# A change to a kernel

A Trainium2 kernel in Tile. Each change is traced through the code before it is run; then its result is given, and at the end why.

## The inputs

From the reference program:

~~~python
kernel_name = 'mk_prb_d1_jaxref_r4_db5d02'
~~~

The reference program's inputs, by name, type and shape:

~~~text
L0_attn_x: float32 [2, 2048, 256]
L0_attn_time_decay: float32 [256]
L0_attn_time_mix_k: float32 [1, 1, 256]
L0_attn_time_mix_v: float32 [1, 1, 256]
L0_attn_time_mix_r: float32 [1, 1, 256]
L0_attn_Wk: float32 [256, 256]
L0_attn_Wv: float32 [256, 256]
L0_attn_Wr: float32 [256, 256]
L0_attn_Wo: float32 [256, 256]
L0_attn_ln_g: float32 [256]
L0_attn_ln_b: float32 [256]
L0_ffn_W1: float32 [8, 256, 1024]
L0_ffn_b1: float32 [8, 1024]
L0_ffn_W2: float32 [8, 1024, 256]
L0_ffn_b2: float32 [8, 256]
L0_ffn_Wr: float32 [256, 8]
L0_ffn_br: float32 [8]
~~~

## The kernel

This version passes the check below. Parts that the changes do not touch are left out, as marked.

~~~python
from contextlib import ExitStack
import concourse.bass as bass
import concourse.tile as tile
from concourse import mybir
from concourse.bass import ts
from concourse.masks import make_identity
from concourse._compat import with_exitstack
F32 = mybir.dt.float32
BF16 = mybir.dt.bfloat16
F16 = mybir.dt.float16
I32 = mybir.dt.int32
AF = mybir.ActivationFunctionType
ALU = mybir.AluOpType
AX = mybir.AxisListType
PSUM = bass.MemoryType.PSUM
DRAM = bass.MemoryType.DRAM
SP = mybir.EngineType.SP
LN_EPS = 1e-5
DEN_EPS = 1e-8
FLT_MAX = 3.4028234663852886e38
@with_exitstack
def rwkv_moe_block(
    ctx: ExitStack,
    tc: tile.TileContext,
    x: bass.AP,
    time_decay: bass.AP,
    time_mix_k: bass.AP,
    time_mix_v: bass.AP,
    time_mix_r: bass.AP,
    wkT: bass.AP,
    wvT: bass.AP,
    wrT: bass.AP,
    woT: bass.AP,
    ln_g: bass.AP,
    ln_b: bass.AP,
    w1: bass.AP,
    b1: bass.AP,
    w2: bass.AP,
    b2: bass.AP,
    w_router: bass.AP,
    b_router: bass.AP,
    out: bass.AP,
):
    nc = tc.nc
    P = 128
    B, T, C = x.shape
    E, _, H = w1.shape
    K = 2
    NC = C // P
    NH = H // P
    TB = 512
    NS = TB // P
    NTOK = B * T
    NB = NTOK // TB
    BPS = T // TB
    NT = NTOK // P
    NTRI, NHALF, NPAIR, NRARE = 5, 2, 27, 11
    NWHOLE = NTRI - NHALF
    HP = P // 2
    U0 = 3 * NTRI
    NU = U0 + 2 * NPAIR + NRARE
    W3 = NPAIR + NRARE
    NW = W3 + NTRI
    NFULL = -((P * (3 * NTRI) + (E - 1) * (2 * P - 1) - K * NTOK) // (2 * P))
    assert (E, NT) == (8, 32)
    ROW = C + 4
    HT = NT // 2
    EW = 32
# ... lines 69 to 72 left out
    const = ctx.enter_context(tc.tile_pool(name="const", bufs=1))
    dram = ctx.enter_context(tc.tile_pool(name="dram", bufs=1, space=DRAM))
    small = ctx.enter_context(tc.tile_pool(name="small", bufs=2))
    w1_own = ctx.enter_context(tc.tile_pool(name="w1_own", bufs=1))
    kvr_pool = ctx.enter_context(tc.tile_pool(name="kvr", bufs=NB // 2))
    ps_h = ctx.enter_context(tc.tile_pool(name="ps_h", bufs=2, space=PSUM))
    ps_y = ctx.enter_context(tc.tile_pool(name="ps_y", bufs=2, space=PSUM))
    ps_a = ctx.enter_context(tc.tile_pool(name="ps_a", bufs=2, space=PSUM))
    ps_t = ctx.enter_context(tc.tile_pool(name="ps_t", bufs=2, space=PSUM))
    table = dram.tile([NTOK, ROW], F32, name="table")
    acc = dram.tile([NTOK + 3 * P, C], F32, name="acc")
    rare = dram.tile([NTOK + P, C], F32, name="rare")
# ... lines 85 to 87 left out
    mixes = projecting.enter_context(tc.tile_pool(name="mixes", bufs=6))
    routing = ctx.enter_context(ExitStack())
    xa_pool = routing.enter_context(tc.tile_pool(name="xa", bufs=1))
    rout = routing.enter_context(tc.tile_pool(name="rout", bufs=1))
    fronts = routing.enter_context(ExitStack())
    rpool = fronts.enter_context(tc.tile_pool(name="rpool", bufs=2, side="right"))
    order = ctx.enter_context(tc.manual_schedule())
    xts = []
    def load_x(b):
        t = rpool.tile([P, NS, C], F32, tag="x", bufs=NB - 1, name=f"x_{b}")
        if b:
            nc.sync.dma_start(t, x_t[:, ts(b, NS), :])
        else:
            for i in range(NS):
                (nc.sync, nc.scalar)[i % 2].dma_start(t[:, i, :], x_t[:, i, :])
        xts.append(t)
    load_x(0)
    br_bc = const.tile([P, E], F32, name="br_bc")
    nc.vector.memset(br_bc, 0.0)
    NV = 6
    rows = rpool.tile([NV * NC, P], F32, bufs=1, name="rows")
    b1_rows = rpool.tile([E * NH, P], F32, bufs=1, name="b1_rows")
# ... lines 110 to 119 left out
    def load_w():
        nm, src = next(sources)
        t = const.tile([P, NC, C], F32, name=nm)
        nc.sync.dma_start(t, src.rearrange("(c p) o -> p c o", p=P))
        attn_w.append(t)
# ... lines 125 to 128 left out
    early = rpool.tile([P, 1], F32, bufs=1, name="early")
# ... lines 130 to 134 left out
    wr_sb = const.tile([P, NC, EW], F32, name="wr_sb")
    nc.gpsimd.memset(wr_sb, 0.0)
    nc.sync.dma_start(wr_sb[:, :, 0:E], w_router.rearrange("(c p) e -> p c e", p=P))
    nc.sync.dma_start(br_bc, b_router.rearrange("(a e) -> a e", a=1).to_broadcast([P, E]))
# ... lines 139 to 142 left out
    ident = const.tile([P, P], F32, name="ident")
    make_identity(nc, ident)
    idle = rpool.tile([P, TB], BF16, bufs=1, name="idle")
    nc.vector.memset(idle, 0.0)
    xaTs = [None] * NB
    xaTs[0] = xa_pool.tile([P, NC, TB + 1], F32, name="xaT_0")
    nc.gpsimd.memset(xaTs[0][:, :, 0:1], 0.0)
    power = rout.tile([P, HT], F32, name="power")
    nc.vector.memset(power, -0.5)
    place = rout.tile([P, 2], F32, name="place")
    nc.gpsimd.iota(
        place, [[NPAIR, 2]], base=0, channel_multiplier=1, allow_small_or_imprecise_dtypes=True
    )
    CH = 8
    def ramp(nm, n):
        t = rout.tile([P, n, 2], F16, name=nm)
        nc.gpsimd.iota(
            t, [[1, n], [0, 2]], base=0, channel_multiplier=0,
            allow_small_or_imprecise_dtypes=True,
        )
        return t
    lo_iota, hi_iota = ramp("lo_iota", P), ramp("hi_iota", NU)
    at_pair = rout.tile([P, 1], F32, name="at_pair")
    at_unit = place[:, 1:2]
    wlim = rout.tile([P, 2 * E], F32, name="wlim")
    nc.vector.memset(wlim, 1.0)
    nc.vector.memset(wlim[:, E - 1 : E], float(1 - E))
    offs = rout.tile([P, 2], F32, name="offs")
    nc.vector.memset(offs, 0.0)
    held = rout.tile([P, 4, 2 * E], F32, name="held")
    nc.vector.memset(held, 0.0)
    prio = rout.tile([P, NT, E], F32, name="prio")
    for e in range(E):
        nc.vector.memset(prio[:, :, e : e + 1], float(E - e))
    den_eps = const.tile([P, 1], F32, name="den_eps")
    nc.vector.memset(den_eps, DEN_EPS)
    ones = const.tile([P, P], BF16, name="ones")
    nc.vector.memset(ones, 1.0)
    restart = rout.tile([P, E, NT], F32, name="restart")
    nc.vector.memset(restart, 1.0)
    nc.vector.memset(restart[:, :, 0:1], 0.0)
    restart5 = rout.tile([P, 5, E], F32, name="restart5")
    nc.vector.memset(restart5, 1.0)
    nc.vector.memset(restart5[:, :, 0:1], 0.0)
    rr_all = rout.tile([P, NT], F32, name="rr_all")
    ve_all = rout.tile([P, NT], F32, name="ve_all")
    rw = rout.tile([P, NT, ROW - C], F32, name="rw")
    sd2 = rw[:, :, 3]
    sps = [ps_y.tile([P, HT, EW], F32, tag="py", name=f"sp{h}") for h in range(2)]
    rrs, mrrs = [None] * NB, [None] * NB
    def mk(nm, shape):
        return rpool.tile(shape, F32, bufs=1, name=nm)
    NORMED = (0, 1, 4, 5, 6, 7)
    def stats(b):
        st, mv = mk(f"st_{b}", [P, NS, 6]), mk(f"mv_{b}", [P, NS, 2])
        mean, var = mv[:, :, 0], mv[:, :, 1]
        at = ts(b, NS)
        rrs[b] = rr_all[:, at]
        w, mrr = mk(f"w_{b}", [P, NS]), None
        for half in ((0, 1), (2, 3)) if b == 0 else (range(NS),):
            for i in half:
                nc.vector.bn_stats(st[:, i, :], xts[b][:, i, :])
            for i in half:
                nc.vector.bn_aggr(mv[:, i, :], st[:, i, :])
            g = slice(half[0], half[-1] + 1)
            nc.gpsimd.tensor_scalar(
                w[:, g], var[:, g], 1.0 + LN_EPS, LN_EPS * LN_EPS, ALU.mult, ALU.add
            )
            nc.gpsimd.tensor_tensor(rrs[b][:, g], w[:, g], power[:, g], ALU.pow)
        if b not in NORMED:
            less_mean, mrr = mk(f"less_mean_{b}", [P, NS]), mk(f"mrr_{b}", [P, NS])
            nc.gpsimd.tensor_scalar(less_mean, mean, -1.0, 0.0, ALU.mult, ALU.add)
            nc.gpsimd.tensor_tensor(mrr, less_mean, rrs[b], ALU.mult)
        nc.gpsimd.tensor_scalar(ve_all[:, at], var, LN_EPS, 0.0, ALU.add, ALU.add)
        mrrs[b] = (mean, mrr)
    def divisors(half):
        at = slice(half * HT, (half + 1) * HT)
        nc.gpsimd.tensor_tensor(rs[:, at], ve_all[:, at], power, ALU.pow)
    def undivided():
        inv_rr = rt("inv_rr", (P, NT))
        nc.vector.reciprocal(inv_rr, rr_all)
        nc.vector.tensor_tensor(sd2, rs, inv_rr, ALU.mult)
    x2s = [None] * NB
    def normed(b):
        xt = xts[b]
        mean, mrr = mrrs[b]
        x2 = x2s[b] = rpool.tile([P, NS, C], F32, tag="x2", bufs=3, name=f"x2_{b}")
# ... lines 230 to 240 left out
    def follow(b):
        if b > 0 and b % BPS:
            nc.gpsimd.tensor_copy(xaTs[b][:, :, 0:1], xaTs[b - 1][:, :, TB : TB + 1])
        elif b > 0:
            nc.gpsimd.memset(xaTs[b][:, :, 0:1], 0.0)
    x2Ts = [None] * NB
    def turned(b):
        x2 = x2s[b]
        x2T = x2Ts[b] = rpool.tile([P, NC, TB], F32, tag="x2T", name=f"x2T_{b}")
        if b:
            xaTs[b] = xa_pool.tile([P, NC, TB + 1], F32, name=f"xaT_{b}")
        xaT = xaTs[b]
        tps = []
        if b == 0:
            m = mixes.tile([P, NC, TB], F32, tag="mix", name="mix0_0")
            nc.vector.tensor_tensor(m[:, :, 0], vecs(5), vecs(1), ALU.mult)
            blends[0].append(m)
        for c in range(NC):
            tp = ps_t.tile([P, TB], F32, tag="pt", name=f"tp_{b}_{c}")
# ... lines 260 to 284 left out
    def turned_on():
        for c in range(NC):
            nc.vector.tensor_copy(x2Ts[0][:, c, :], first_tps[c])
    blends = [[] for _ in range(NB)]
    s8s = [None] * NB
    def scored(b):
        p8 = ps_a.tile([P, P], F32, tag="pa", name=f"p8_{b}")
        for c in range(NC):
            for t in range(NS):
                nc.tensor.matmul(
                    p8[t * EW : (t + 1) * EW, :], wr_sb[:, c, :], x2Ts[b][:, c, ts(t, P)],
                    start=(c == 0), stop=(c == NC - 1), skip_group_check=True,
                    tile_position=(0, t * EW),
                )
        s8s[b] = rpool.tile([P, P], F32, tag="s8", name=f"s8_{b}")
        nc.scalar.copy(s8s[b], p8)
    def routed(b):
        i = b * NS % HT
        sp = sps[b * NS // HT][:, i : i + NS, :]
        nc.tensor.transpose(sp.rearrange("p t e -> p (t e)"), s8s[b], ident)
    BY_DX = (1, 2)
    ahead = []
    def parts(b, i):
        m = mixes.tile([P, NC, TB], F32, tag="mix", name=f"mix{i}_{b}")
        for c in range(NC):
            nc.scalar.activation(
                m[:, c, :], xaTs[b][:, c, 0:TB], AF.Copy, scale=unmixed[:, i, c : c + 1]
            )
            if c == NC - 1:
                ahead.append(m)
            yield
    def weighted(b, i):
        for _ in parts(b, i):
            pass
    def preparer():
        for b in range(max(BY_DX) + 1, NB):
            for i in range(3):
                yield from parts(b, i)
    preparing = preparer()
    def blender():
        for b in range(NB):
            now, last = xaTs[b][:, :, 1 : TB + 1], xaTs[b][:, :, 0:TB]
            if b in BY_DX:
                dx = rpool.tile([P, NC, TB], F32, tag="dx", bufs=1, name=f"dx_{b}")
                nc.vector.tensor_tensor(dx, now, last, ALU.subtract)
            for i in range(3) if b else (1, 2):
                if b in BY_DX:
                    m = mixes.tile([P, NC, TB], F32, tag="mix", name=f"mix{i}_{b}")
# ... lines 333 to 346 left out
    def mix(n):
        for _ in range(n):
            next(blending)
    kvr = [None] * NB
    NFIRST, WITHOUT = 9, (16, 17)
    def pieces():
        done = 0
        for b in range(NB):
            pool = kvr_pool if b < NB // 2 else kvr_late
            kvr[b] = pool.tile([P, 3, NC, TB], F32, tag="kvr", name=f"kvr_{b}")
            for i, (w, f, sign) in enumerate(
                ((wk_sb, AF.Exp, 1.0), (wv_sb, AF.Copy, 1.0), (wrr_sb, AF.Exp, -1.0))
            ):
                for o in range(NC):
                    m = blends[b][i]
                    p = ps_a.tile([P, TB], F32, tag="pa", name=f"p{i}_{b}_{o}")
# ... lines 363 to 372 left out
    def some(n):
        for _ in range(n):
            next(projected)
    def rt(nm, shape=(P, NT, E), dtype=F32, tag=None):
        return rout.tile(list(shape), dtype, tag=tag or nm, name=nm)
# ... lines 378 to 381 left out
    hot = rt("hot", (P, NT, E), BF16)
    def bt(ap, n=NT):
        return ap.unsqueeze(2).to_broadcast([P, n, E])
    def be(ap):
        return ap.unsqueeze(2).to_broadcast([P, E, NT])
    def first_best(s, m, top, h):
        nc.vector.tensor_reduce(m, s, AX.X, ALU.max)
        nc.vector.tensor_tensor(cand, s, bt(m), ALU.is_equal)
        nc.vector.tensor_tensor(cand, cand, prio, ALU.mult)
        nc.vector.tensor_reduce(top, cand, AX.X, ALU.max)
        nc.vector.tensor_tensor(h, cand, bt(top), ALU.is_equal)
# ... lines 393 to 410 left out
    warm = ps_h.tile([P, TB], F32, tag="ph", name="warm")
    def keep_warm(n):
        for _ in range(n):
            nc.tensor.matmul(warm, idle[:, 0:P], idle, start=True, stop=True)
    keep_warm(13)
    stats(0)
    normed(0)
    colp = ps_t.tile([P, NV * NC], F32, tag="pt", name="colp")
    nc.tensor.transpose(colp, rows, ident[: NV * NC, : NV * NC])
    cols = const.tile([P, NV * NC], F32, name="cols")
    nc.scalar.copy(cols, colp)
    b1_cols = const.tile([P, E * NH], F32, name="b1_cols")
    b1cols = dram.tile([E, P, NH], F32, name="b1cols")
    def vecs(i):
        return cols[:, i * NC : (i + 1) * NC]
    def vec(i, c):
        return cols[:, i * NC + c : i * NC + c + 1]
    td = const.tile([P, NC], F32, name="td")
    unmixed = const.tile([P, 3, NC], F32, name="unmixed")
# ... lines 430 to 432 left out
    first_by = const.tile([P, 2, NC], F32, name="first_by")
    nc.vector.tensor_tensor(first_by[:, 0, :], vecs(4), vecs(1), ALU.mult)
    nc.vector.tensor_tensor(first_by[:, 1, :], vecs(4), unmixed[:, 0, :], ALU.mult)
    turned(0)
    stats(1)
    upper = const.tile([P, P], BF16, name="upper")
    nc.gpsimd.memset(upper, 1.0)
    nc.gpsimd.affine_select(
        out=upper, in_=upper, compare_op=ALU.is_gt, fill=0.0, base=0,
        pattern=[[1, P]], channel_multiplier=-1,
    )
    token = rout.tile([P, NT], F16, name="token")
    for i in range(2):
        nc.gpsimd.iota(
            token[:, i * HT : (i + 1) * HT], [[P, HT]], base=(-NTOK // 2, 1)[i],
            channel_multiplier=1, allow_small_or_imprecise_dtypes=True,
        )
    rest_row = rout.tile([P, NU], F32, name="rest_row")
    at = 0
    for n, size in ((NTRI, 3), (NPAIR, 2), (NRARE, 1)):
        nc.gpsimd.iota(
            rest_row[:, at : at + n * size].rearrange("p (a b) -> p a b", b=size),
            [[0, n], [P, size]],
            base=NTOK, channel_multiplier=1, allow_small_or_imprecise_dtypes=True,
        )
        at += n * size
    less = rout.tile([P, NU], F32, name="less")
    nc.gpsimd.tensor_scalar(less, rest_row, float(-NTOK // 2), 0.0, ALU.add, ALU.add)
    zero = rpool.tile([P, C], F32, bufs=1, name="zero")
    nc.gpsimd.memset(zero, 0.0)
    keep_warm(2)
    some(2)
# ... lines 465 to 468 left out
    some(2)
    turned(1)
    follow(1)
    nc.scalar.activation(td, vecs(0), AF.Exp)
# ... lines 473 to 480 left out
    mix(1)
    turned(2)
    follow(2)
    some(1)
# ... lines 485 to 536 left out
    b1p = ps_t.tile([P, E * NH], F32, tag="pt", name="b1p")
# ... lines 538 to 548 left out
    kvr_late = ctx.enter_context(tc.tile_pool(name="kvr_late", bufs=NB // 2, side="right"))
    some(6)
    pre = ps_t.tile([P, 2, E * NT], F32, tag="pt", name="pre")
    hot_e = hot.rearrange("p t e -> p e t")
    for i, m in ((1, ones), (0, upper)):
        nc.tensor.matmul(
            pre[:, i, :].rearrange("p (e t) -> p e t", e=E), m, hot_e, start=True, stop=True
        )
    diff = rt("diff", (P, NT))
    nc.gpsimd.tensor_tensor(diff, m2, m1, ALU.subtract)
    e2 = rt("e2", (P, NT))
    nc.scalar.activation(e2, diff, AF.Exp)
    tot = rt("tot", (P, NT))
    nc.gpsimd.tensor_scalar(tot, e2, 1.0, 0.0, ALU.add, ALU.add)
    mix(3)
    some(4)
# ... lines 565 to 572 left out
    rank_flat = rank.rearrange("p e t -> p (e t)")
    nc.vector.tensor_tensor(rank_flat, cum_flat, pre[:, 1, :], ALU.subtract)
    nc.vector.tensor_scalar(ni[:, 1, :], ni[:, 0, :], 8, None, ALU.logical_shift_right)
    nc.vector.tensor_scalar(ni[:, 2, :], ni[:, 0, :], 2 * P - 1, None, ALU.bitwise_and)
    nc.vector.tensor_tensor(rank_flat, rank_flat, pre[:, 0, :], ALU.add)
    vv, rem = rt("vv", (P, E)), rt("rem", (P, E))
    nc.vector.tensor_copy(rem, ni[:, 2, :])
    nc.vector.tensor_copy(vv, ni[:, 1, :])
    fhs = rt("fhs", (P, 5, E))
    over, odd = rt("over", (P, E)), rt("odd", (P, E))
    nc.vector.tensor_scalar(over, rem, float(P + 1), None, ALU.is_ge)
    g1 = rt("g1", (P, NT))
    nc.vector.scalar_tensor_tensor(odd, rem, 1.0, over, ALU.is_ge, ALU.subtract)
    nc.vector.reciprocal(g1, tot)
    wish, short, upto = rt("wish", (P, E)), rt("short", (P, E)), rt("upto", (P, 3, E))
    nc.vector.scalar_tensor_tensor(wish, vv, 1.0, odd, ALU.is_ge, ALU.mult)
    pr = rt("pr", (P, E))
    nc.vector.tensor_tensor(pr, vv, over, ALU.add)
    nc.vector.scalar_tensor_tensor(short, rem, float(HP), wish, ALU.is_le, ALU.mult)
    three = rt("three", (P, E))
    nc.vector.scalar_tensor_tensor(three, odd, -64.0, pr, ALU.mult, ALU.add)
    first = restart5[:, 0, :]
    nc.vector.tensor_tensor_scan(upto[:, 0, :], first, short, 0.0, ALU.mult, ALU.add)
    nc.vector.tensor_scalar(three, three, 3.0, None, ALU.is_ge)
    own_h, own_w = rt("own_h", (P, E)), rt("own_w", (P, E))
    nc.vector.scalar_tensor_tensor(
        own_h, upto[:, 0, :], float(NHALF), short, ALU.is_le, ALU.mult
    )
    nc.vector.tensor_tensor_scan(upto[:, 2, :], first, three, 0.0, ALU.mult, ALU.add)
    used = rt("used", (P, 2))
    nc.vector.tensor_scalar(
        used[:, 0:1], upto[:, 0, E - 1 : E], float(NHALF), -1.0, ALU.min, ALU.mult
    )
    nc.vector.tensor_tensor(wish, wish, own_h, ALU.subtract)
    nc.vector.tensor_tensor(fhs[:, 2, :], odd, own_h, ALU.subtract)
    nc.vector.tensor_tensor_scan(upto[:, 1, :], first, wish, 0.0, ALU.mult, ALU.add)
    nc.vector.tensor_tensor(pr, pr, own_h, ALU.subtract)
    nc.vector.tensor_scalar(
        used[:, 1:2], upto[:, 1, E - 1 : E], float(NWHOLE), -1.0, ALU.min, ALU.mult
    )
    nc.vector.scalar_tensor_tensor(
        own_w, upto[:, 1, :], float(NWHOLE), wish, ALU.is_le, ALU.mult
    )
    lim3 = rt("lim3", (P, 3))
    nc.vector.tensor_scalar(
        lim3[:, 0:1], used[:, 1:2], float(2 - NWHOLE), None, ALU.is_ge
    )
    nc.vector.tensor_tensor(fhs[:, 2, :], fhs[:, 2, :], own_w, ALU.subtract)
    nc.vector.tensor_tensor(pr, pr, own_w, ALU.subtract)
    nc.vector.tensor_scalar(
        lim3[:, 1:2], used[:, 1:2], lim3[:, 0:1], float(NWHOLE), ALU.subtract, ALU.add
    )
    got = rt("got", (P, 3, E))
    nc.vector.scalar_tensor_tensor(
        got[:, 0, :], upto[:, 2, :], lim3[:, 0:1], three, ALU.is_le, ALU.mult
    )
    nc.vector.tensor_scalar(
        lim3[:, 2:3], lim3[:, 1:2], used[:, 0:1], float(NHALF), ALU.add, ALU.add
    )
    nc.vector.scalar_tensor_tensor(
        got[:, 1, :], upto[:, 2, :], lim3[:, 1:2], three, ALU.is_le, ALU.mult
    )
    nc.vector.tensor_tensor(own_w, own_w, got[:, 0, :], ALU.add)
    nc.vector.scalar_tensor_tensor(
        got[:, 2, :], upto[:, 2, :], lim3[:, 2:3], three, ALU.is_le, ALU.mult
    )
    nc.vector.tensor_tensor(fhs[:, 3, :], own_w, got[:, 1, :], ALU.add)
    nc.vector.tensor_tensor(own_h, own_h, got[:, 1, :], ALU.subtract)
    nc.vector.tensor_tensor(fhs[:, 1, :], got[:, 2, :], over, ALU.is_lt)
    nc.vector.scalar_tensor_tensor(
        got[:, 0, :], got[:, 0, :], 2.0, got[:, 2, :], ALU.mult, ALU.add
    )
    nc.vector.tensor_tensor(fhs[:, 4, :], own_h, got[:, 2, :], ALU.add)
    nc.vector.tensor_tensor(pr, pr, fhs[:, 1, :], ALU.subtract)
    nc.vector.tensor_tensor(fhs[:, 0, :], pr, got[:, 0, :], ALU.subtract)
    fcum = rt("fcum", (P, 5, E))
    nc.vector.tensor_tensor_scan(
        fcum.rearrange("p a e -> p (a e)"), restart5.rearrange("p a e -> p (a e)"),
        fhs.rearrange("p a e -> p (a e)"), 0.0, ALU.mult, ALU.add,
    )
    thr = rt("thr", (P, E))
    nc.vector.tensor_scalar(thr, fhs[:, 0, :], float(2 * P), None, ALU.mult)
    fbef = rt("fbef", (P, 5, E))
    nc.vector.tensor_tensor(fbef, fcum, fhs, ALU.subtract)
    full = fcum[:, 0, E - 1 : E]
    pairs = rt("pairs", (P, 1))
    nc.vector.tensor_tensor(pairs, full, fcum[:, 1, E - 1 : E], ALU.add)
    base_t, base_o = rt("base_t", (P, E)), rt("base_o", (P, E))
    nc.vector.tensor_scalar(
        base_t, fbef[:, 3, :], float(3 * P), float(-U0 * P), ALU.mult, ALU.add
    )
    nc.vector.tensor_scalar(
        base_o, fbef[:, 4, :], float(3 * P), float((3 * NWHOLE - U0) * P), ALU.mult, ALU.add
    )
    base_h = rt("base_h", (P, E))
    nc.vector.scalar_tensor_tensor(
        base_h, fbef[:, 1, :], full, fhs[:, 1, :], ALU.add, ALU.mult
    )
    pairs_p = rt("pairs_p", (P, 1))
    nc.vector.tensor_scalar(pairs_p, pairs, float(P), None, ALU.mult)
    at_s = rt("at_s", (P, E))
    nc.vector.tensor_scalar(at_s, fbef[:, 2, :], pairs, float(P), ALU.add, ALU.mult)
    nc.vector.scalar_tensor_tensor(base_t, fhs[:, 3, :], 1.0, base_t, ALU.is_ge, ALU.mult)
    nc.vector.tensor_tensor(base_o, base_o, fhs[:, 4, :], ALU.mult)
    base_s = rt("base_s", (P, E))
    nc.vector.tensor_scalar(base_s, at_s, float(NPAIR * P), pairs_p, ALU.min, ALU.max)
    nc.vector.scalar_tensor_tensor(
        base_t, base_h, float(2 * P), base_t, ALU.mult, ALU.add
    )
    nc.vector.tensor_tensor(base_s, base_s, at_s, ALU.add)
    base_f = rt("base_f", (P, E))
    nc.vector.tensor_scalar(
        base_f, fbef[:, 0, :], float(2 * P), float(U0 * P), ALU.mult, ALU.add
    )
    nc.vector.tensor_tensor(base_s, base_s, fhs[:, 2, :], ALU.mult)
    nc.vector.tensor_tensor(base_t, base_t, base_o, ALU.add)
    delta = rt("delta", (P, E))
    nc.vector.scalar_tensor_tensor(
        delta, fcum[:, 0, :], float(-2 * P), base_t, ALU.mult, ALU.add
    )
    nc.vector.tensor_tensor(delta, delta, base_s, ALU.add)
    some(1)
    pos = rt("pos", (P, E, NT), tag="cand")
    nc.vector.tensor_tensor(pos, rank, be(thr), ALU.is_ge)
    nc.vector.tensor_tensor(pos, pos, be(delta), ALU.mult)
    nc.vector.tensor_tensor(pos, pos, rank, ALU.add)
# ... lines 699 to 701 left out
    some(1)
    nc.gpsimd.tensor_tensor(rw[:, :, 2], e2, g1, ALU.mult)
    nc.gpsimd.tensor_tensor(rw[:, :, 1], g1, rw[:, :, 2], ALU.subtract)
    nc.sync.dma_start(table_t[:, :, C:ROW], rw)
    posk = rt("posk", (P, K, NT))
    for k, h in enumerate((hot1, hot2)):
        at = rt(f"at{k}", tag=("score", "rest")[k])
        nc.vector.tensor_tensor(at, pos_t, h, ALU.mult)
        nc.vector.tensor_reduce(posk[:, k, :], at, AX.X, ALU.add)
    posi = rt("posi", (P, K * NT), I32)
    nc.vector.tensor_copy(posi, posk.rearrange("p k t -> p (k t)"))
    half = rt("half", (P, 2, K * NT), I32)
    nc.vector.tensor_scalar(half[:, 0, :], posi, P - 1, None, ALU.bitwise_and)
    nc.vector.tensor_scalar(half[:, 1, :], posi, 7, None, ALU.logical_shift_right)
    lohi = rt("lohi", (P, 2, K * NT), F16)
    nc.vector.tensor_copy(lohi, half)
# ... lines 718 to 720 left out
    whose_i = const.tile([P, NW], I32, name="whose_i")
    rarely = const.tile([P, 1], I32, name="rarely")
    mine = const.tile([P, NW], F32, name="mine")
    whose = ps_t.tile([P, NW], F32, tag="pt", name="whose")
    def experts_of_places():
        nc.vector.tensor_scalar(
            at_pair, place[:, 0:1], 0.5, NPAIR / 2, ALU.mult, ALU.add
        )
        nc.vector.tensor_copy(offs[:, 1:2], full)
        nc.vector.tensor_tensor(at_pair, at_pair, place[:, 0:1], ALU.min)
        lim = rt("lim", (P, 2, E))
        nc.vector.tensor_tensor(
            lim, fcum[:, 0:2, :], offs.unsqueeze(2).to_broadcast([P, 2, E]), ALU.add
        )
        nc.vector.scalar_tensor_tensor(
            held[:, 0, :], lim.rearrange("p a e -> p (a e)"), at_pair, wlim,
            ALU.is_le, ALU.mult,
        )
        before_s = rt("before_s", (P, 1))
        nc.vector.tensor_scalar(before_s, pairs, float(NPAIR), pairs, ALU.max, ALU.add)
        nth = rt("nth", (P, 1))
        nc.vector.tensor_tensor(nth, at_unit, before_s, ALU.subtract)
        nc.vector.tensor_scalar(held[:, 1, 0:E], fcum[:, 2, :], nth, None, ALU.is_le)
        nc.vector.tensor_scalar(
            held[:, 2:4, 0:E], fcum[:, 3:5, :], place[:, 0:1], None, ALU.is_le
        )
        by = rt("by", (P, 4))
        nc.vector.tensor_reduce(by, held, AX.X, ALU.add)
        paired = rt("paired", (P, 1))
        nc.vector.tensor_scalar(paired, nth, 0.0, None, ALU.is_lt)
        expert = rt("expert", (P, 1))
        nc.vector.tensor_scalar(
            expert, by[:, 0:1], by[:, 1:2], paired, ALU.subtract, ALU.mult
        )
        nc.vector.tensor_scalar(expert, expert, by[:, 1:2], float(E - 1), ALU.add, ALU.min)
        on_row = rt("on_row", (P, NW), BF16)
        for i, (at, n) in enumerate(((W3, NWHOLE), (W3 + NWHOLE, NHALF))):
            nc.vector.tensor_scalar(
                on_row[:, at : at + n], ident[:, 0:n], by[:, 2 + i : 3 + i], float(E - 1),
                ALU.mult, ALU.min,
            )
        nc.vector.tensor_scalar(on_row[:, 0:W3], ident[:, 0:W3], expert, None, ALU.mult)
        nc.tensor.matmul(whose, ones, on_row, start=True, stop=True)
    def experts_later():
        last = rt("last", (P, 2))
        nc.vector.tensor_scalar(last[:, 0:1], fcum[:, 2, E - 1 : E], pairs, None, ALU.add)
        nc.vector.tensor_scalar(
            last[:, 1:2], last[:, 0:1], float(NPAIR), pairs, ALU.min, ALU.max
        )
        nc.vector.tensor_scalar(
            last[:, 0:1], last[:, 0:1], last[:, 1:2], float(-2 * NPAIR), ALU.add, ALU.add
        )
        nc.vector.tensor_scalar_max(rarely, last[:, 0:1], 0.0)
        nc.vector.tensor_scalar(mine, whose, -1.0, float(E), ALU.mult, ALU.add)
    inv = ps_y.tile([P, NU], F32, tag="py", name="inv")
    opool = routing.enter_context(tc.tile_pool(name="opool", bufs=3))
    MIX, SOME = (0, 1, 0, 1, 0, 1, 0, 1), (1, 1, 1, 1, 1, 1, 1, 0)
    for i0 in range(0, K * NT, CH):
        tables = []
        for nm, n, src, ramp2 in (("a", P, lo, lo_iota), ("b", NU, hi, hi_iota)):
            t = opool.tile([P, CH // 2, n, 2], F16, tag=f"oh_{nm}", name=f"oh_{nm}_{i0}")
# ... lines 782 to 787 left out
            )
            tables.append(t)
        a, bq = tables
        bt_ = opool.tile([P, CH // 2, NU, 2], F16, tag="oh_t", name=f"oh_t_{i0}")
# ... lines 792 to 810 left out
    into = const.tile([P, NU], I32, name="into")
    nc.vector.scalar_tensor_tensor(into, row, float(NTOK // 2), empty, ALU.add, ALU.add)
    frm = const.tile([P, NU], I32, name="frm")
# ... lines 814 to 823 left out
    gpool = ctx.enter_context(tc.tile_pool(name="gpool", bufs=4, side="right"))
    wpool = ctx.enter_context(tc.tile_pool(name="wpool", bufs=2, side="right"))
    before, carry = {}, {}
    def scans(b, o):
        first = b % BPS == 0
        ek, v = kvr[b][:, 0, o, :], kvr[b][:, 1, o, :]
        decay = td[:, o : o + 1].to_broadcast([P, TB])
        last = [0.0, 0.0] if first else carry[o]
        d = a1.tile([P, TB], F32, tag=f"den{o}", name=f"den_{b}_{o}")
        n = a1.tile([P, TB], F32, tag=f"num{o}", name=f"num_{b}_{o}")
        nc.vector.tensor_tensor_scan(d, decay, ek, last[0], ALU.mult, ALU.add)
        kv = a1.tile([P, TB], F32, tag="kv", name=f"kv_{b}_{o}")
        nc.vector.tensor_tensor(kv, ek, v, ALU.mult)
        nc.vector.tensor_tensor_scan(n, decay, kv, last[1], ALU.mult, ALU.add)
        before[o] = (d, n)
        if (b + 1) % BPS:
            carry[o] = []
            for i, t in enumerate((d, n)):
                c = small.tile([P, 1], F32, tag=f"last{o}{i}", name=f"last{i}_{b}_{o}")
                nc.vector.tensor_copy(c, t[:, TB - 1 : TB])
                carry[o].append(c)
    def gated(b, o):
        d, n = before[o]
        er = kvr[b][:, 2, o, :]
        dn = a1.tile([P, TB], F32, tag="dn", name=f"dn_{b}_{o}")
        nc.scalar.activation(dn, d, AF.Identity, bias=den_eps)
        nc.vector.scalar_tensor_tensor(dn, er, 1.0, dn, ALU.add, ALU.mult)
        nc.vector.reciprocal(dn, dn)
        nc.vector.tensor_tensor(
            kvr[b][:, 0, o, :].rearrange("p (n m) -> p m n", n=NS),
            n.rearrange("p (m n) -> p m n", n=NS), dn.rearrange("p (m n) -> p m n", n=NS),
            ALU.mult,
        )
    seq = []
    for i in range(NPAIR - NFULL):
        seq.append(NPAIR - 1 - i)
        if i < NTRI:
            seq.append(W3 + i)
    SW = len(seq)
    seq += list(range(NFULL - 1, -1, -1))
    NSTEP = len(seq)
    seq += list(range(NPAIR, W3))
    assert len(seq) == NW
    def units(w):
        if w >= W3:
            return [3 * (w - W3) + i for i in range(3)]
        return [U0 + 2 * w, U0 + 2 * w + 1] if w < NPAIR else [U0 + NPAIR + w]
    def sizes(w):
        return [P, P, HP if w >= W3 + NWHOLE else P][: len(units(w))]
    weights, rows_of, xTs, gates = {}, {}, {}, {}
    def expert_of(s):
        w = seq[s]
        return nc.values_load(
            whose_i[0:1, w : w + 1], engines=[SP], min_val=0, max_val=E - 1,
            skip_runtime_bounds_check_because="held to the experts by a minimum above",
        )
    def load_first(s):
        ev = expert_of(s)
        pool = wpool if s % 3 else w1_own
        b1_sb = pool.tile([P, NH], F32, tag="b1", name=f"b1_{s}")
        nc.sync.dma_start(b1_sb, b1cols[bass.ds(ev, 1)].rearrange("a p h -> p (a h)"))
        w1_sb = pool.tile([P, NC, H], F32, tag="w1", name=f"w1_{s}")
        nc.sync.dma_start(w1_sb, w1[bass.ds(ev, 1)].rearrange("a (c p) h -> p (a c) h", p=P))
        weights[s, 1] = (w1_sb, b1_sb)
    def load_second(s):
        ev = expert_of(s)
        b2_sb = wpool.tile([P, C], F32, tag="b2", name=f"b2_{s}")
        nc.sync.dma_start(b2_sb, b2[bass.ds(ev, 1), :].to_broadcast([P, C]))
        w2_sb = wpool.tile([P, NH, C], F32, tag="w2", name=f"w2_{s}")
        nc.sync.dma_start(w2_sb, w2[bass.ds(ev, 1)].rearrange("a (c p) d -> p (a c) d", p=P))
        weights[s, 2] = (w2_sb, b2_sb)
    def gather(s):
        rows_of[s] = []
        for i, (u, n) in enumerate(zip(units(seq[s]), sizes(seq[s]))):
            g = gpool.tile(
                [P, ROW], F32, tag=f"xg{i}", bufs=4 if i < 2 else 2, name=f"xg_{s}_{i}"
            )[0:n, :]
            nc.gpsimd.indirect_dma_start(
                out=g, out_offset=None, in_=table,
                in_offset=bass.IndirectOffsetOnAxis(ap=frm[0:n, u : u + 1], axis=0),
                bounds_check=NTOK - 1,
            )
            rows_of[s].append(g)
    def unnorm(s):
        for g in rows_of[s]:
            nc.vector.tensor_scalar(
                g[:, 0:C], g[:, 0:C], g[:, C + 3 : C + 4], None, ALU.mult
            )
    def gate(s):
        gates[s] = []
        for i, g in enumerate(rows_of[s]):
            n = g.shape[0]
            gm = small.tile([P, 1], F32, tag=f"gm{i}", name=f"gm_{s}_{i}")[0:n, :]
            nc.vector.tensor_scalar(
                gm, g[:, C : C + 1], mine[0:n, seq[s] : seq[s] + 1], g[:, C + 1 : C + 2],
                ALU.is_equal, ALU.mult,
            )
            g1_ = small.tile([P, 1], F32, tag=f"gate{i}", bufs=3, name=f"gate_{s}_{i}")[0:n, :]
            nc.vector.tensor_tensor(g1_, gm, g[:, C + 2 : C + 3], ALU.add)
            gates[s].append(g1_)
    def turn(s):
        n = sum(g.shape[0] for g in rows_of[s])
        xT = xTs[s] = gpool.tile([P, NC, n], F32, tag="xT", bufs=2, name=f"xT_{s}")
        chunks = [range(NC)] if n <= 2 * P else [[c] for c in range(NC)]
        for cs in chunks:
            xp = ps_t.tile([P, len(cs), n], F32, tag="pt", name=f"xp_{s}_{cs[0]}")
            for i, g in enumerate(rows_of[s]):
                m = g.shape[0]
                for c in cs:
                    nc.tensor.transpose(
                        xp[:, c - cs[0], i * P : i * P + m], g[:, ts(c, P)], ident[0:m, 0:m]
                    )
            nc.vector.tensor_copy(xT[:, cs[0] : cs[-1] + 1, :], xp)
    def first_product(s):
        w1_sb, b1_sb = weights[s, 1]
        xT = xTs[s]
        n = xT.shape[2]
        hs = []
        for j in range(NH):
            hp = ps_h.tile([P, n], F32, tag="ph", name=f"hp_{s}_{j}")
            for c in range(NC):
                nc.tensor.matmul(
                    hp, w1_sb[:, c, ts(j, P)], xT[:, c, :], start=(c == 0), stop=(c == NC - 1)
                )
            h = hpool.tile([P, 3 * P], F32, tag="h", name=f"h_{s}_{j}")
            nc.scalar.activation(h[:, 0:n], hp, AF.Relu, bias=b1_sb[:, j : j + 1])
            hs.append(h)
        return hs
    def second_product(s, hs, i):
        w2_sb, b2_sb = weights[s, 2]
        u = units(seq[s])[i]
        n = sizes(seq[s])[i]
        yp = ps_y.tile([P, C], F32, tag="py", name=f"yp_{s}_{i}")
        y = ypool.tile([P, C], F32, tag="y", name=f"y_{s}_{i}")[0:n, :]
        if n == P:
            for j in range(NH):
                nc.tensor.matmul(
                    yp, hs[j][:, ts(i, P)], w2_sb[:, j, :], start=(j == 0), stop=(j == NH - 1)
                )
            nc.vector.tensor_tensor(y, yp, b2_sb, ALU.add)
        else:
            for j in range(NH // 2):
                for k in range(2):
                    nc.tensor.matmul(
                        yp[k * HP : (k + 1) * HP, :],
                        hs[j + k * NH // 2][:, i * P : i * P + n], w2_sb[:, j + k * NH // 2, :],
                        start=(j == 0), stop=(j == NH // 2 - 1), skip_group_check=True,
                        tile_position=(0, k * HP),
                    )
            nc.scalar.copy(y, yp[HP:P, :])
            nc.vector.tensor_tensor(y, y, b2_sb[0:n, :], ALU.add)
            nc.vector.tensor_tensor(y, yp[0:HP, :], y, ALU.add)
        nc.vector.tensor_scalar(y, y, gates[s][i], None, ALU.mult)
        to, last = out_rows, NTOK - 1
# ... lines 978 to 999 left out
    a1 = ctx.enter_context(tc.tile_pool(name="a1", bufs=1))
    hpool = ctx.enter_context(tc.tile_pool(name="hpool", bufs=NH + 2))
    ypool = ctx.enter_context(tc.tile_pool(name="ypool", bufs=5))
# ... lines 1003 to 1034 left out
    def as_rows(b, i):
        return kvr[b][:, i].rearrange("p c t -> p (c t)").rearrange("p (n d) -> p n d", d=C)
    for b in range(NB):
        size = NS if b in (NB - 3, NB - 2) else 2
# ... lines 1039 to 1041 left out
    for i, (b, t, n) in enumerate(late):
        pool, tag = pools[i // 2 % 4]
        op = pool.tile([P, n, C], F32, tag=tag, name=f"op_{b}_{t}")
# ... lines 1045 to 1078 left out
_P = "L0_attn_"
_F = "L0_ffn_"
_INS = [
# ... lines 1082 to 1085 left out
_TRANSPOSED = {_P + "Wk", _P + "Wv", _P + "Wr", _P + "Wo"}
def kernel(**inputs):
# ... lines 1088 to 1094 left out
    for name in _INS:
# ... lines 1096 to 1098 left out
        args.append(
            nc.dram_tensor(
# ... lines 1101 to 1103 left out
    shape = _np.asarray(inputs[_P + "x"]).shape
    o = nc.dram_tensor("out_0_dram", shape, _mybir.dt.float32, kind="ExternalOutput").ap()
# ... lines 1106 to 1110 left out
~~~

## The check

Each version is built for the chip and then run in the instruction-level simulator with its race detector on. The run must end, and the outputs must be finite and agree with the reference within bounds. A version can fail by a data race, a semaphore race, a deadlock, NaN or inf, wrong values, a read of memory that it has not written, or a refusal by the build. The simulator fills memory that was never written with NaN and refuses most reads of bytes that still belong to an earlier tile. Tile gives a tile its slot at its first write; tiles of one tag take their slots in the order in which the code first writes them, while other ready work may be reordered; a deadlock over slots is found when the kernel is built. The race detector takes semaphore waits and drains, with what follows from them, as order. Queue order serves between TensorE's matmuls and transposes, except in the row-tile case below; on another engine it does not order a compute instruction's write after an earlier compute instruction's read, whatever the distance. It also counts as data races, when nothing orders them, two engines on one PSUM bank and 32-partition quadrant, reads included; two matmuls from different row tiles of one tiling mode into one bank and quadrant; and two Pool instructions in which different Q7 cores both read or both write the same 16 partitions, the cores being counted from each operand's start partition. A wait on an engine's compute instruction covers its earlier compute instructions. Most reads of SBUF or PSUM bytes last written under another tensor's name are refused, padding included.

## Change 1, to the kernel above

~~~diff
--- before.py
+++ after.py
@@ -54,13 +54,14 @@
     NB = NTOK // TB
     BPS = T // TB
     NT = NTOK // P
-    NTRI, NHALF, NPAIR, NRARE = 5, 2, 27, 11
+    NTRI, NHALF, NPART, NPAIR, NRARE = 5, 2, 2, 25, 17
     NWHOLE = NTRI - NHALF
     HP = P // 2
-    U0 = 3 * NTRI
+    U0 = 3 * (NTRI + NPART)
     NU = U0 + 2 * NPAIR + NRARE
     W3 = NPAIR + NRARE
-    NW = W3 + NTRI
+    WP = W3 + NTRI
+    NW = WP + NPART
     NFULL = -((P * (3 * NTRI) + (E - 1) * (2 * P - 1) - K * NTOK) // (2 * P))
     assert (E, NT) == (8, 32)
     ROW = C + 4
@@ -169,7 +170,7 @@
     nc.vector.memset(wlim[:, E - 1 : E], float(1 - E))
     offs = rout.tile([P, 2], F32, name="offs")
     nc.vector.memset(offs, 0.0)
-    held = rout.tile([P, 4, 2 * E], F32, name="held")
+    held = rout.tile([P, 5, 2 * E], F32, name="held")
     nc.vector.memset(held, 0.0)
     prio = rout.tile([P, NT, E], F32, name="prio")
     for e in range(E):
@@ -181,9 +182,12 @@
     restart = rout.tile([P, E, NT], F32, name="restart")
     nc.vector.memset(restart, 1.0)
     nc.vector.memset(restart[:, :, 0:1], 0.0)
-    restart5 = rout.tile([P, 5, E], F32, name="restart5")
-    nc.vector.memset(restart5, 1.0)
-    nc.vector.memset(restart5[:, :, 0:1], 0.0)
+    restart6 = rout.tile([P, 6, E], F32, name="restart6")
+    nc.vector.memset(restart6, 1.0)
+    nc.vector.memset(restart6[:, :, 0:1], 0.0)
+    base_3 = rout.tile([P, 3, E], F32, name="base_3")
+    for i, n in enumerate((0, NWHOLE, NTRI)):
+        nc.gpsimd.memset(base_3[:, i, :], float((3 * n - U0) * P))
     rr_all = rout.tile([P, NT], F32, name="rr_all")
     ve_all = rout.tile([P, NT], F32, name="ve_all")
     rw = rout.tile([P, NT, ROW - C], F32, name="rw")
@@ -449,7 +453,7 @@
         )
     rest_row = rout.tile([P, NU], F32, name="rest_row")
     at = 0
-    for n, size in ((NTRI, 3), (NPAIR, 2), (NRARE, 1)):
+    for n, size in ((NTRI + NPART, 3), (NPAIR, 2), (NRARE, 1)):
         nc.gpsimd.iota(
             rest_row[:, at : at + n * size].rearrange("p (a b) -> p a b", b=size),
             [[0, n], [P, size]],
@@ -578,20 +582,28 @@
     vv, rem = rt("vv", (P, E)), rt("rem", (P, E))
     nc.vector.tensor_copy(rem, ni[:, 2, :])
     nc.vector.tensor_copy(vv, ni[:, 1, :])
-    fhs = rt("fhs", (P, 5, E))
+    fhs = rt("fhs", (P, 6, E))
     over, odd = rt("over", (P, E)), rt("odd", (P, E))
     nc.vector.tensor_scalar(over, rem, float(P + 1), None, ALU.is_ge)
     g1 = rt("g1", (P, NT))
     nc.vector.scalar_tensor_tensor(odd, rem, 1.0, over, ALU.is_ge, ALU.subtract)
     nc.vector.reciprocal(g1, tot)
-    wish, short, upto = rt("wish", (P, E)), rt("short", (P, E)), rt("upto", (P, 3, E))
+    wish, short, upto = rt("wish", (P, E)), rt("short", (P, E)), rt("upto", (P, 4, E))
+    first = restart6[:, 0, :]
+    part = rt("part", (P, E))
+    nc.vector.scalar_tensor_tensor(part, rem, float(P + HP), over, ALU.is_le, ALU.mult)
     nc.vector.scalar_tensor_tensor(wish, vv, 1.0, odd, ALU.is_ge, ALU.mult)
+    nc.vector.tensor_tensor_scan(upto[:, 3, :], first, part, 0.0, ALU.mult, ALU.add)
+    nc.vector.scalar_tensor_tensor(short, rem, float(HP), wish, ALU.is_le, ALU.mult)
+    nc.vector.scalar_tensor_tensor(
+        fhs[:, 5, :], upto[:, 3, :], float(NPART), part, ALU.is_le, ALU.mult
+    )
     pr = rt("pr", (P, E))
+    nc.vector.tensor_tensor(over, over, fhs[:, 5, :], ALU.subtract)
+    three = rt("three", (P, E))
+    nc.vector.tensor_tensor(three, odd, fhs[:, 5, :], ALU.add)
     nc.vector.tensor_tensor(pr, vv, over, ALU.add)
-    nc.vector.scalar_tensor_tensor(short, rem, float(HP), wish, ALU.is_le, ALU.mult)
-    three = rt("three", (P, E))
-    nc.vector.scalar_tensor_tensor(three, odd, -64.0, pr, ALU.mult, ALU.add)
-    first = restart5[:, 0, :]
+    nc.vector.scalar_tensor_tensor(three, three, -64.0, pr, ALU.mult, ALU.add)
     nc.vector.tensor_tensor_scan(upto[:, 0, :], first, short, 0.0, ALU.mult, ALU.add)
     nc.vector.tensor_scalar(three, three, 3.0, None, ALU.is_ge)
     own_h, own_w = rt("own_h", (P, E)), rt("own_w", (P, E))
@@ -645,24 +657,21 @@
     nc.vector.tensor_tensor(fhs[:, 4, :], own_h, got[:, 2, :], ALU.add)
     nc.vector.tensor_tensor(pr, pr, fhs[:, 1, :], ALU.subtract)
     nc.vector.tensor_tensor(fhs[:, 0, :], pr, got[:, 0, :], ALU.subtract)
-    fcum = rt("fcum", (P, 5, E))
+    fcum = rt("fcum", (P, 6, E))
     nc.vector.tensor_tensor_scan(
-        fcum.rearrange("p a e -> p (a e)"), restart5.rearrange("p a e -> p (a e)"),
+        fcum.rearrange("p a e -> p (a e)"), restart6.rearrange("p a e -> p (a e)"),
         fhs.rearrange("p a e -> p (a e)"), 0.0, ALU.mult, ALU.add,
     )
     thr = rt("thr", (P, E))
     nc.vector.tensor_scalar(thr, fhs[:, 0, :], float(2 * P), None, ALU.mult)
-    fbef = rt("fbef", (P, 5, E))
+    fbef = rt("fbef", (P, 6, E))
     nc.vector.tensor_tensor(fbef, fcum, fhs, ALU.subtract)
     full = fcum[:, 0, E - 1 : E]
     pairs = rt("pairs", (P, 1))
     nc.vector.tensor_tensor(pairs, full, fcum[:, 1, E - 1 : E], ALU.add)
-    base_t, base_o = rt("base_t", (P, E)), rt("base_o", (P, E))
-    nc.vector.tensor_scalar(
-        base_t, fbef[:, 3, :], float(3 * P), float(-U0 * P), ALU.mult, ALU.add
-    )
-    nc.vector.tensor_scalar(
-        base_o, fbef[:, 4, :], float(3 * P), float((3 * NWHOLE - U0) * P), ALU.mult, ALU.add
+    base_t, base_o = rt("base_t", (P, E)), rt("base_o", (P, 3, E))
+    nc.vector.scalar_tensor_tensor(
+        base_o, fbef[:, 3:6, :], float(3 * P), base_3, ALU.mult, ALU.add
     )
     base_h = rt("base_h", (P, E))
     nc.vector.scalar_tensor_tensor(
@@ -672,20 +681,21 @@
     nc.vector.tensor_scalar(pairs_p, pairs, float(P), None, ALU.mult)
     at_s = rt("at_s", (P, E))
     nc.vector.tensor_scalar(at_s, fbef[:, 2, :], pairs, float(P), ALU.add, ALU.mult)
-    nc.vector.scalar_tensor_tensor(base_t, fhs[:, 3, :], 1.0, base_t, ALU.is_ge, ALU.mult)
-    nc.vector.tensor_tensor(base_o, base_o, fhs[:, 4, :], ALU.mult)
+    nc.vector.scalar_tensor_tensor(
+        base_o, fhs[:, 3:6, :], 1.0, base_o, ALU.is_ge, ALU.mult
+    )
     base_s = rt("base_s", (P, E))
     nc.vector.tensor_scalar(base_s, at_s, float(NPAIR * P), pairs_p, ALU.min, ALU.max)
-    nc.vector.scalar_tensor_tensor(
-        base_t, base_h, float(2 * P), base_t, ALU.mult, ALU.add
-    )
+    nc.vector.tensor_reduce(base_t, base_o.rearrange("p a e -> p e a"), AX.X, ALU.add)
     nc.vector.tensor_tensor(base_s, base_s, at_s, ALU.add)
     base_f = rt("base_f", (P, E))
     nc.vector.tensor_scalar(
         base_f, fbef[:, 0, :], float(2 * P), float(U0 * P), ALU.mult, ALU.add
     )
     nc.vector.tensor_tensor(base_s, base_s, fhs[:, 2, :], ALU.mult)
-    nc.vector.tensor_tensor(base_t, base_t, base_o, ALU.add)
+    nc.vector.scalar_tensor_tensor(
+        base_t, base_h, float(2 * P), base_t, ALU.mult, ALU.add
+    )
     delta = rt("delta", (P, E))
     nc.vector.scalar_tensor_tensor(
         delta, fcum[:, 0, :], float(-2 * P), base_t, ALU.mult, ALU.add
@@ -742,9 +752,9 @@
         nc.vector.tensor_tensor(nth, at_unit, before_s, ALU.subtract)
         nc.vector.tensor_scalar(held[:, 1, 0:E], fcum[:, 2, :], nth, None, ALU.is_le)
         nc.vector.tensor_scalar(
-            held[:, 2:4, 0:E], fcum[:, 3:5, :], place[:, 0:1], None, ALU.is_le
-        )
-        by = rt("by", (P, 4))
+            held[:, 2:5, 0:E], fcum[:, 3:6, :], place[:, 0:1], None, ALU.is_le
+        )
+        by = rt("by", (P, 5))
         nc.vector.tensor_reduce(by, held, AX.X, ALU.add)
         paired = rt("paired", (P, 1))
         nc.vector.tensor_scalar(paired, nth, 0.0, None, ALU.is_lt)
@@ -754,7 +764,7 @@
         )
         nc.vector.tensor_scalar(expert, expert, by[:, 1:2], float(E - 1), ALU.add, ALU.min)
         on_row = rt("on_row", (P, NW), BF16)
-        for i, (at, n) in enumerate(((W3, NWHOLE), (W3 + NWHOLE, NHALF))):
+        for i, (at, n) in enumerate(((W3, NWHOLE), (W3 + NWHOLE, NHALF), (WP, NPART))):
             nc.vector.tensor_scalar(
                 on_row[:, at : at + n], ident[:, 0:n], by[:, 2 + i : 3 + i], float(E - 1),
                 ALU.mult, ALU.min,
@@ -854,9 +864,11 @@
             n.rearrange("p (m n) -> p m n", n=NS), dn.rearrange("p (m n) -> p m n", n=NS),
             ALU.mult,
         )
+    turns = list(range(NPAIR - 1, NFULL - 1, -1))
+    turns[1:1] = list(range(WP, NW))
     seq = []
-    for i in range(NPAIR - NFULL):
-        seq.append(NPAIR - 1 - i)
+    for i, w in enumerate(turns):
+        seq.append(w)
         if i < NTRI:
             seq.append(W3 + i)
     SW = len(seq)
@@ -866,9 +878,11 @@
     assert len(seq) == NW
     def units(w):
         if w >= W3:
-            return [3 * (w - W3) + i for i in range(3)]
+            return [3 * (w - W3) + i for i in range(3 if w < WP else 2)]
         return [U0 + 2 * w, U0 + 2 * w + 1] if w < NPAIR else [U0 + NPAIR + w]
     def sizes(w):
+        if w >= WP:
+            return [P, HP]
         return [P, P, HP if w >= W3 + NWHOLE else P][: len(units(w))]
     weights, rows_of, xTs, gates = {}, {}, {}, {}
     def expert_of(s):
@@ -894,13 +908,13 @@
         weights[s, 2] = (w2_sb, b2_sb)
     def gather(s):
         rows_of[s] = []
-        for i, (u, n) in enumerate(zip(units(seq[s]), sizes(seq[s]))):
+        for i, u in enumerate(units(seq[s])):
             g = gpool.tile(
                 [P, ROW], F32, tag=f"xg{i}", bufs=4 if i < 2 else 2, name=f"xg_{s}_{i}"
-            )[0:n, :]
+            )
             nc.gpsimd.indirect_dma_start(
                 out=g, out_offset=None, in_=table,
-                in_offset=bass.IndirectOffsetOnAxis(ap=frm[0:n, u : u + 1], axis=0),
+                in_offset=bass.IndirectOffsetOnAxis(ap=frm[:, u : u + 1], axis=0),
                 bounds_check=NTOK - 1,
             )
             rows_of[s].append(g)
@@ -912,28 +926,25 @@
     def gate(s):
         gates[s] = []
         for i, g in enumerate(rows_of[s]):
-            n = g.shape[0]
+            n = sizes(seq[s])[i]
             gm = small.tile([P, 1], F32, tag=f"gm{i}", name=f"gm_{s}_{i}")[0:n, :]
             nc.vector.tensor_scalar(
-                gm, g[:, C : C + 1], mine[0:n, seq[s] : seq[s] + 1], g[:, C + 1 : C + 2],
+                gm, g[0:n, C : C + 1], mine[0:n, seq[s] : seq[s] + 1], g[0:n, C + 1 : C + 2],
                 ALU.is_equal, ALU.mult,
             )
             g1_ = small.tile([P, 1], F32, tag=f"gate{i}", bufs=3, name=f"gate_{s}_{i}")[0:n, :]
-            nc.vector.tensor_tensor(g1_, gm, g[:, C + 2 : C + 3], ALU.add)
+            nc.vector.tensor_tensor(g1_, gm, g[0:n, C + 2 : C + 3], ALU.add)
             gates[s].append(g1_)
     def turn(s):
-        n = sum(g.shape[0] for g in rows_of[s])
+        n, turned = sum(sizes(seq[s])), P * len(rows_of[s])
         xT = xTs[s] = gpool.tile([P, NC, n], F32, tag="xT", bufs=2, name=f"xT_{s}")
         chunks = [range(NC)] if n <= 2 * P else [[c] for c in range(NC)]
         for cs in chunks:
-            xp = ps_t.tile([P, len(cs), n], F32, tag="pt", name=f"xp_{s}_{cs[0]}")
+            xp = ps_t.tile([P, len(cs), turned], F32, tag="pt", name=f"xp_{s}_{cs[0]}")
             for i, g in enumerate(rows_of[s]):
-                m = g.shape[0]
                 for c in cs:
-                    nc.tensor.transpose(
-                        xp[:, c - cs[0], i * P : i * P + m], g[:, ts(c, P)], ident[0:m, 0:m]
-                    )
-            nc.vector.tensor_copy(xT[:, cs[0] : cs[-1] + 1, :], xp)
+                    nc.tensor.transpose(xp[:, c - cs[0], ts(i, P)], g[:, ts(c, P)], ident)
+            nc.vector.tensor_copy(xT[:, cs[0] : cs[-1] + 1, :], xp[:, :, 0:n])
     def first_product(s):
         w1_sb, b1_sb = weights[s, 1]
         xT = xTs[s]
~~~

### Trace

1. Hunks, in order.
   - Constants: NPART=2, NPAIR 27→25, NRARE 11→17, U0 15→21, WP added, NW from WP.
   - `held` gets 5 rows; `restart5` becomes `restart6`; `base_3` is new, with three Pool memsets.
   - `rest_row` has 7 triples of units.
   - The planning chain gains `part`, `upto[:, 3]` and `fhs[:, 5]`; `over` and `three` are altered.
   - `fcum` and `fbef` are 6 deep. `base_o` is [P,3,E], reduced into `base_t`.
   - `held[:, 2:5]`, `by` 5 wide, a third `on_row` range.
   - `turns` and `seq`; `units` and `sizes` for w ≥ WP.
   - `gather` takes 128 rows always; `gate` slices; `turn` transposes whole tiles and copies `0:n`.

2. Counts. W3=42, WP=47, NW=49, NU=21+50+17=88. NFULL = -((1920+1785-8192)//256) = 18. `turns` is 24..18 (7 entries), and `turns[1:1]` puts 47, 48 after 24, giving 9. `seq` begins 24,42,47,43,48,44,23,45,22,46,21,...: SW=14, then 18 more make NSTEP=32, then 17 make 49. `assert len(seq) == NW` holds. Before the change SW and NSTEP were also 14 and 32, and triples still stand at steps 1,3,5,7,9; a part step has two units, as the pair it displaces.

3. Is every new byte written before it is read? `restart6` is memset whole, then column 0. `base_3` has rows 0, 1, 2 memset to -2688, -1536, -768. All three start at partition 0, so each Q7 core keeps its own partitions, and the bytes are disjoint. `fhs` rows: 5 before the scan by `fhs[:, 5, :], upto[:, 3, :]`, 2, 3, 1, 4, 0 by the old lines. `first` now stands before its first use, the scan into `upto[:, 3, :]`. `three` is created before the add of `odd`. Nothing is read early.

4. Does the planning stay consistent? `part` is `(rem<=192)*over` with the old `over` (rem>=129). At most two experts by rank get `fhs[:, 5]`. For them `over` drops to 0, so `pr`=vv, `fhs[:, 1]` = (0<0) = 0, and `fhs[:, 0]`=vv. `odd` was computed from the old `over`, so it stays 0. The line `three, three, -64.0, pr` keeps them out of `three`, so an expert has one tail place. Their tail of 129..192 rows fits P+HP=192.

5. Can the summed bases collide, or `>= 1` differ from the old product by `fhs[:, 4]`? `own_h` needs `odd`; `three` excludes it; `got1` lies within `got2` since lim2 = lim1 + used0 + 2 with used0 ≥ -2. So `fhs[:, 4]` is 0 or 1 and the two forms agree. Row 3 and row 4 both set for one expert? A `three` expert in `got1` has row 4 = 0-1+1 = 0. An odd expert loses `own_h` from `wish` before `own_w`. Exclusive.

6. Where do part tokens land? For rank ≥ thr, `delta` carries `-2P*fcum0 + base_t`; `base_f` is fbef0*2P + 21P. Assuming the unprinted lines after `pos` still add `base_f`, the place is rank - thr + 21·128 + base_t. For part index 0, base_t = -768, so 15·128: unit 15. `units(47)` is 3·5+0,1 = [15,16]; `units(48)` = [18,19]. Whole and half triples get units 0..8 and 9..14. Pairs start at 21. Units 17 and 20 hold no token and are gathered by no step.

7. Capacity with fewer pairs? Pairs past NPAIR take two rare units: `before_s` is max(pairs,25)+pairs, and `at_pair` is min(w, w/2+12.5), so w=25 and 26 give 25 and 25.5, both pair 25. The ordinary region has 67 units. A hard case: two large part experts (no triples usable), five others with one token, one with 129: 8192-258-5-129=7800, 30 whole pairs, 60+2+5=67 units. Six others with 129 each: 27+6 pairs, 66. Two experts with 4096 each: 32-3-1=28 pairs, 56. These fit. `rarely` is formed from NPAIR and follows.

8. Expert lookup. `held[:, 2:5, 0:E]` compares `fcum[:, 3:6, :]` with the partition number; columns E..2E-1 stay zero from the memset, so `by[:, 4]` counts experts passed. `on_row` covers 0:42, 42:45, 45:47, 47:49, that is all 49 columns `whose` reads. `min` with 7 keeps an idle slot legal for `values_load`.

9. Do the wider gathers bring in bad rows? Unit 11 and 14 (halves) and 16, 19 now use `frm[64:128, u]`. Positions there carry no token, so they are empties of the same `inv`, as in any unfilled unit of 128 rows. The lines that make `frm` are left out. The passing version already gathers full units with unfilled places through this same array, then transposes and multiplies them. `rows_of` tiles were allocated [P, ROW] before too, so slots do not grow, and the whole tile is now written.

10. `turn`. The four PSUM pools of two make eight banks, so a tile is one bank; the old pair shape [P,NC,256] thus implies NC=2. A part step: n=192, turned=256, one chunk, `xp` [P,2,256] F32 = 2048 bytes, exactly a bank. A half triple: n=320, two chunks, [P,1,384] = 1536 bytes. Every column is written by `ts(i, P)` for each i, and `xp[:, :, 0:n]` matches `xT`. The local name `turned` hides the earlier function only inside `turn`, which does not call it. Transposes share TensorE on one full row tile, so the Trainium skill's in-order writes into PSUM apply.

11. Products for a part. `hp` is [P,192], `h[:, 0:192]` written. For i=1, n=64: `hs[..][:, i * P : i * P + n]` is 128:192. The column-tiled branch writes `yp[0:64]` and `yp[64:128]`, positions (0,0) and (0,64): different quadrants, each opened by its own `start`. `gates[s][1]` has 64 rows, `y` has 64. The scatter after it is partly left out, so its slices are not judged.

12. Operand rules and space. `base_o` ops are F32 SBUF on VectorE, in place on equal patterns; the reduce runs along the free dimension, stride E. Growth is small: `oh_b` and `oh_t` rise 128 bytes a buffer over three, the rest tens of bytes each, near 1.5 KiB; the total cannot be formed. `hi` reaches 87, exact in F16.

13. Weighing. No fault emerges. The riskiest access is the read of `frm` rows 64..127 for half units, supported by full units' unfilled places going through `ap=frm[:, u : u + 1]` alike. Remaining doubt is the hidden scatter, the conditional loop over 17 rare steps, and space. The forecast is that the check is passed.

Verdict before the run: it passes the check (chance of passing: 85 in 100).

### Result

The version passed the check.

## Why change 1 passed

A near version read memory that it had not written, or went out of bounds:

~~~text
RuntimeError: Attempt to read data for sbuf tensor rest_row_295 (id: 70) accessed memory that's partially uninitialized
~~~

From that version to this one:

~~~diff
--- before.py
+++ after.py
@@ -454,5 +454,5 @@
     rest_row = rout.tile([P, NU], F32, name="rest_row")
     at = 0
-    for n, size in ((NTRI, 3), (NPAIR, 2), (NRARE, 1)):
+    for n, size in ((NTRI + NPART, 3), (NPAIR, 2), (NRARE, 1)):
         nc.gpsimd.iota(
             rest_row[:, at : at + n * size].rearrange("p (a b) -> p a b", b=size),
~~~

The change raises `U0` to `3 * (NTRI + NPART)`, so `NU` grows from 15 + 54 + 11 = 80 to 21 + 50 + 17 = 88. `rest_row` is `[P, NU]`, but it is filled by a loop that spells out the groups again. The easiest break was to widen the tile and leave that list behind.

The line that keeps it right is `for n, size in ((NTRI + NPART, 3), (NPAIR, 2), (NRARE, 1)):`. Its steps of `at` are 7 × 3 = 21, 25 × 2 = 50 and 17 × 1 = 17, together 88: every column is written.

The near version kept `(NTRI, 3)`. Its loop stops at 15 + 50 + 17 = 82, so columns 82 to 87 are never written. The message fits this: it calls the memory read of `rest_row_295` "partially uninitialized". It names neither the columns nor the reader; likely it is `nc.gpsimd.tensor_scalar(less, rest_row, float(-NTOK // 2), 0.0, ALU.add, ALU.add)`, which reads all `NU` columns right after the loop.

The deciding rule, that memory never written may as a rule not be read, comes from the stated check and the message. In the kernel before the change the same list was enough, because `U0 = 3 * NTRI` matched `(NTRI, 3)`. A simulator pass shows nothing about a chip; there it is not run.

The trace in hindsight. The forecast was right, but no step counts the columns written in `rest_row`: step 1 only notes "7 triples", and step 3, which asks whether every new byte is written, leaves it out. The count 21 + 50 + 17 = 88 stands in step 2 for `NU` alone.

Step 10 is false in "thus implies NC=2": `[P,NC,256]` F32 takes NC × 1024 bytes, so a 2048-byte bank shows only that NC is at most 2.

Step 9 rests on the left-out lines that make `frm`, and step 6 on an assumed addition of `base_f`. The pass settles, for the run inputs, the doubts of step 13 over space, the hidden scatter and the rare steps. The capacity cases of step 7 are worked by hand; nothing shows that they were run.

To carry over. When a change adds a group to a total that sizes a tile, such as `NU`, re-add every loop that fills such a tile group by group and check that its last column equals the new width before the first whole-tile read.
